# A change to a kernel

A Trainium2 kernel in raw Bass. Each change is traced through the code before it is run; then its result is given, and at the end why.

## The inputs

The reference program's inputs, by name, type and shape:

~~~text
x: float32 [3125, 256]
src: int32 [53125]
dst: int32 [53125]
edge_type_16: int32 [53125]
edge_weight1: float32 [53125, 1]
L0_gnn_W1: float32 [256, 256]
L0_gnn_b1: float32 [256]
L0_gnn_W2: float32 [256, 256]
L0_gnn_b2: float32 [256]
L0_gnn_W3: float32 [256, 256]
L0_gnn_b3: float32 [256]
L0_ffn_Wr: float32 [256, 8]
L0_ffn_br: float32 [8]
L0_ffn_W1: float32 [8, 256, 256]
L0_ffn_b1: float32 [8, 256]
L0_ffn_g1: float32 [8, 256]
L0_ffn_be1: float32 [8, 256]
L0_ffn_m1: float32 [8, 256]
L0_ffn_v1: float32 [8, 256]
L0_ffn_W2: float32 [8, 256, 256]
L0_ffn_b2: float32 [8, 256]
L0_ffn_g2: float32 [8, 256]
L0_ffn_be2: float32 [8, 256]
L0_ffn_m2: float32 [8, 256]
L0_ffn_v2: float32 [8, 256]
L0_ffn_Wo: float32 [8, 256, 256]
L0_ffn_bo: float32 [8, 256]
L1_gnn_weight: float32 [16, 256, 256]
L1_gnn_gate_weight: float32 [16, 256, 1]
L1_ffn_Wr: float32 [256, 8]
L1_ffn_br: float32 [8]
L1_ffn_W1: float32 [8, 256, 512]
L1_ffn_b1: float32 [8, 512]
L1_ffn_W2: float32 [8, 512, 256]
L1_ffn_b2: float32 [8, 256]
L1_ffn_gamma: float32 [256]
L1_ffn_beta: float32 [256]
~~~

## The kernel

This version passes the check below. Parts that the changes do not touch are left out, as marked.

~~~python
from contextlib import ExitStack
import concourse.bass as bass
from concourse import mybir
from concourse.alu_op_type import AluOpType as ALU
F32 = mybir.dt.float32
BF16 = mybir.dt.bfloat16
I32 = mybir.dt.int32
ACT = mybir.ActivationFunctionType
AX_X = mybir.AxisListType.X
P = 128
N_NODES = 3125
N_EDGES = 53125
D = 256
HALVES = D // P
TILES = -(-N_NODES // P)
ROWS = TILES * P
TAIL = N_NODES - (TILES - 1) * P
CHUNK = 5
CHUNKS = TILES // CHUNK
UNITS = -(-CHUNK // 2)
CROWS = CHUNK * P
NH = CROWS // 2
GE = 8
GROUP = GE * P
GROUPS = -(-N_EDGES // GROUP)
GTAIL = N_EDGES - (GROUPS - 1) * GROUP
RING = 4
RELS = 16
E0 = 8
F1 = 512
FT = F1 // P
TOP_K = 2
LN_EPS = 1e-5
BN_EPS = 1e-3
PROLOGUE = 12
FOLLOW = [12, 12, 12, 4, 0]
AGGS = 4
LO = 64
HI = ROWS // LO
BIG = 4096.0
CAPACITY = float(-(-(N_NODES * 5) // (4 * E0)))
class Steps:
    def __init__(self, eng, sem, turn=0, per_turn=0):
        self.eng, self.sem, self.n, self.base, self.per_turn = eng, sem, 0, turn * per_turn, per_turn
    def done(self, ins):
        ins.then_inc(self.sem, 1)
        self.n += 1
        self.eng.wait_ge(self.sem, self.base + self.n)
    def end(self):
        assert self.n == self.per_turn, self.n
def mix_plan(follow):
    if follow > E0:
        return 3, E0 - 1, follow - 3 - (E0 - 1)
    return (3, 0, follow - 3) if follow else (0, 0, 0)
def build(nc, a, out):
    with ExitStack() as ctx:
        _build(nc, a, out, ctx)
def _build(nc, a, out, ctx):
    def sb(name, shape, dt=F32):
        return ctx.enter_context(nc.sbuf_tensor(name, shape, dt))
    def sem(name):
        return ctx.enter_context(nc.semaphore(name))
    gcn_table = [nc.dram_tensor(f"gcn_table{l}", (ROWS, D), F32).ap() for l in range(3)]
    rel_table = nc.dram_tensor("rel_table", (ROWS * RELS, D), F32).ap()
    x_res = sb("x_res", [P, TILES, D])
    xn = sb("xn", [P, TILES, D])
    xt = sb("xt", [P, HALVES, ROWS + P])
    union = sb("union", [P, 10240])
    ring = union[:, 0:8192].rearrange("p (s j f) -> p s j f", s=RING, j=GE)
    onehot = union[:, 8192:10240].rearrange("p (s j w) -> p s j w", s=2, j=GE)
    rows = sb("rows", [P, CHUNK, D])
    xs = sb("xs", [P, HALVES, CROWS])
    stage = union[:, 0:8192].rearrange("p (s r f) -> p s r f", s=2, r=RELS)
    hh = union[:, 0:5120].rearrange("p (s m n) -> p s m n", s=2, m=FT)
    lo1h = union[:, 0:512].bitcast(BF16).rearrange("p (s j w) -> p s j w", s=2, j=GE)
    hi1h = union[:, 512:512 + GE * HI].bitcast(BF16).rearrange("p (s j b t) -> p s j b t", s=2, j=GE, b=2)
    gspread = union[:, 1280:1536].rearrange("p (k q) -> p k q", k=2)
    edge_i = union[:, 2048:6144].bitcast(I32).rearrange("p (k e) -> p k e", k=4)
    edge_f = union[:, 6144:10240].rearrange("p (k e) -> p k e", k=4)
    gw = sb("gw", [P, 3, HALVES, D])
    gb = sb("gb", [P, 3, D])
    weights = sb("weights", [P, 3, E0 * HALVES * D])
    wa, wb, wc = (weights[:, i, :].rearrange("p (e k f) -> p e k f", e=E0, k=HALVES) for i in range(3))
    rw = weights[:, 0:2, :].rearrange("p k (r f) -> p k r f", r=RELS)
    rg = sb("rg", [P, HALVES, RELS])
    s1 = weights[:, 2, 0:2048].rearrange("p (s k f) -> p s k f", s=TOP_K, k=HALVES)
    s2 = weights[:, 2, 2048:4096].rearrange("p (s k f) -> p s k f", s=TOP_K, k=FT)
    ident = sb("ident", [P, P])
    ones = sb("ones", [P, P])
    iota_w = sb("iota_w", [P, P])
    digits = sb("digits", [P, 2, GROUPS, GE], BF16)
    iota_bf = sb("iota_bf", [P, P], BF16)
    zero_bf = sb("zero_bf", [P, P], BF16)
    row_mask = sb("row_mask", [P, TILES])
    zero_f = sb("zero_f", [P, 2])
    dstc = sb("dstc", [P, GROUPS, GE])
    wgtc = sb("wgtc", [P, GROUPS, GE])
    scratch = xn[:, :, :].rearrange("p t f -> p (t f)")
    tmpc = scratch[:, 0:4 * GROUPS * GE].rearrange("p (k g j) -> p k g j", k=4, j=GE)
    tmpci = scratch[:, 1664:1664 + 3 * GROUPS * GE].bitcast(I32).rearrange("p (k g j) -> p k g j", k=3, j=GE)
    h1 = scratch[:, 0:1280].rearrange("p (m n) -> p m n", m=2)
    h2 = scratch[:, 1280:2560].rearrange("p (m n) -> p m n", m=2)
    bob = scratch[:, 2560:4608].rearrange("p (e f) -> p e f", e=E0)
    tmpe = scratch[:, 4096:6144].rearrange("p (k e) -> p k e", k=2)
# ... lines 105 to 134 left out
    sel_i = sb("sel_i", [1, 4], I32)
    mean_t = sb("mean_t", [P, HALVES])
    b1s = union[0:FT, 5120:5376].rearrange("p (s f) -> p s f", s=TOP_K)
    b1c = sb("b1c", [P, TOP_K, FT])
    b2s = union[0:1, 5376:5888].rearrange("p (s f) -> p s f", s=TOP_K)
    wsel = sb("wsel", [P, TOP_K])
    b2m = union[0:1, 5888:6400].rearrange("p (s f) -> p s f", s=2)
    gam = sb("gam", [P, D])
    bet = sb("bet", [P, D])
    ps = ctx.enter_context(nc.psum_tensor("ps", [P, 8, 512], F32))
# ... lines 145 to 147 left out
        sem(n) for n in ("once_steps", "mix_steps", "back_steps", "out_steps"))
# ... lines 149 to 154 left out
    hist_1h, hist_mm, hist_done = sem("hist_1h"), sem("hist_mm"), sem("hist_done")
# ... lines 156 to 168 left out
    y_mm, y_ev = sem("y_mm"), sem("y_ev")
    gelu_done, row_ready, rows_free = sem("gelu_done"), sem("row_ready"), sem("rows_free")
    rout_mm, rout_max, rout_exp, rout_ready = (sem("rout_" + n) for n in ("mm", "max", "exp", "ready"))
    ld_bo = sem("ld_bo")
    bn_tr, bn_var, bn_sd, bn_ready = (sem("bn_" + n) for n in ("tr", "var", "sd", "ready"))
    l1_mm, l1_ev, l2_mm, l2_ev, yo_mm, yo_ev = (sem(n) for n in ("l1_mm", "l1_ev", "l2_mm", "l2_ev", "yo_mm", "yo_ev"))
    xr_copied = sem("xr_copied")
    gate_mm, gate_ready = sem("gate_mm"), sem("gate_ready")
    rel_mm, rel_ev_a, rel_ev_v, rel_out = sem("rel_mm"), sem("rel_ev_a"), sem("rel_ev_v"), [sem("rel_out0"), sem("rel_out1")]
    back_mm, back_ev = sem("back_mm"), sem("back_ev")
    rows_copied, beta_added, fin_scaled = sem("rows_copied"), sem("beta_added"), sem("fin_scaled")
    mean_mm, mean_ev, log_mm, exp_in, exp_out = (sem(n) for n in ("mean_mm", "mean_ev", "log_mm", "exp_in", "exp_out"))
    sel_ready, sel_ld, sel_tr, sel_ev, wsel_in, wsel_mm = (
        sem(n) for n in ("sel_ready", "sel_ld", "sel_tr", "sel_ev", "wsel_in", "wsel_mm"))
    b2_ready, w2_scaled = sem("b2_ready"), sem("w2_scaled")
    hid_mm, hid_ev, fo_mm, fo_ev, fin_ready, out_done = (
        sem(n) for n in ("hid_mm", "hid_ev", "fo_mm", "fo_ev", "fin_ready", "out_done"))
    block = ctx.enter_context(nc.Block())
    @block.sync
    def _(sp):
        for k, name in enumerate(("dst", "src", "edge_type_16")):
            sp.wait_ge(consts, 4)
            sp.dma_start(edge_i[0:GROUPS - 1, k, :],
                         a[name][0:(GROUPS - 1) * GROUP].rearrange("(g e) -> g e", g=GROUPS - 1)).then_inc(ld_edges, 16)
            sp.dma_start(edge_i[GROUPS - 1:GROUPS, k, 0:GTAIL],
                         a[name][(GROUPS - 1) * GROUP:N_EDGES].rearrange("(g e) -> g e", g=1)).then_inc(ld_edges, 16)
# ... lines 195 to 198 left out
        sp.dma_start(x_res[:, 0:TILES - 1, :],
                     a["x"][0:(TILES - 1) * P, :].rearrange("(t p) f -> p t f", p=P)).then_inc(ld_x, 16)
        sp.dma_start(x_res[0:TAIL, TILES - 1, :], a["x"][(TILES - 1) * P:N_NODES, :]).then_inc(ld_x, 16)
        for l in range(3):
            sp.dma_start(gw[:, l, :, :], a[f"L0_gnn_W{l + 1}"].rearrange("(k p) f -> p k f", p=P)).then_inc(ld_gcn, 16)
# ... lines 204 to 213 left out
        for k in range(HALVES):
            sp.dma_start(rg[:, k, :], a["L1_gnn_gate_weight"][:, k * P:(k + 1) * P, :].rearrange("r p o -> p (r o)"),
                         allow_slow_non_contiguous=True).then_inc(ld_rel, 16)
        sp.dma_start(wr1[:, :, :], a["L1_ffn_Wr"].rearrange("(k p) e -> p k e", p=P)).then_inc(ld_mix2, 16)
        sp.dma_start(small[:, 0, :], a["L1_ffn_br"].rearrange("(o e) -> o e", o=1)).then_inc(ld_mix2, 16)
        sp.dma_start(gam[:, :], a["L1_ffn_gamma"].partition_broadcast(P)).then_inc(ld_mix2, 16)
        sp.dma_start(bet[:, :], a["L1_ffn_beta"].partition_broadcast(P)).then_inc(ld_mix2, 16)
        def chunk_out(table, c, src, done):
            sp.dma_start(table[bass.ds(c * CROWS, CROWS), :].rearrange("(u p) f -> p u f", p=P), src).then_inc(done, 16)
        for c in range(CHUNKS):
            sp.wait_ge(ln_row[0], (c + 1) * CHUNK)
            chunk_out(gcn_table[0], c, xn[:, c * CHUNK:(c + 1) * CHUNK, :], table_out[0])
        sp.wait_ge(table_out[0], 16 * CHUNKS)
        sp.wait_ge(tr_mm[0], TILES)
        sp.dma_start(bob[:, :, :], a["L0_ffn_bo"].partition_broadcast(P)).then_inc(ld_bo, 16)
        sp.sem_inc(rows_free, 1)
        for l in range(2):
            with sp.Fori(0, CHUNKS) as c:
                sp.wait_ge(row_ready, c * CHUNK + (l * TILES + CHUNK))
                chunk_out(gcn_table[l + 1], c, rows[:, :, :], table_out[l + 1])
                sp.wait_ge(table_out[l + 1], c * 16 + 16)
                sp.sem_inc(rows_free, 1)
        last = (CHUNKS - 1) * E0
        for e in range(E0):
            for i, used in enumerate((l1_mm, l2_mm)):
                sp.wait_ge(used, (last + e + 1) * 2)
                sp.dma_start(rw[:, i, 2 * e:2 * e + 2, :], a["L1_gnn_weight"][2 * e:2 * e + 2, i * P:(i + 1) * P, :]
                             .rearrange("r p f -> p r f")).then_inc(ld_rel, 16)
        def rel_rows(k, s, n):
            sp.wait_ge(rel_ev_a, k * 4 + 8)
            sp.wait_ge(rel_ev_v, k * 4 + 8)
            sp.dma_start(rel_table[bass.ds(k * P * RELS, P * RELS), :].rearrange("(p r) f -> p r f", r=RELS),
                         stage[:, s, :, :]).then_inc(rel_out[s], 16)
        with sp.Fori(0, TILES // 2) as k2:
            rel_rows(k2 * 2, 0, k2)
            rel_rows(k2 * 2 + 1, 1, k2)
        rel_rows(TILES - 1, 0, TILES // 2)
        sp.wait_ge(sel_ready, 1)
        for s in range(TOP_K):
            e = sp.value_load(sel_i[0:1, s:s + 1], min_val=0, max_val=E0 - 1)
            sp.dma_start(s1[:, s, :, :], a["L1_ffn_W1"][bass.ds(e, 1), :, :]
                         .rearrange("o (k p) f -> p (o k) f", p=P)).then_inc(sel_ld, 16)
            sp.dma_start(s2[:, s, :, :], a["L1_ffn_W2"][bass.ds(e, 1), :, :]
                         .rearrange("o (k p) f -> p (o k) f", p=P)).then_inc(sel_ld, 16)
            sp.dma_start(b1s[:, s, :], a["L1_ffn_b1"][bass.ds(e, 1), :]
                         .rearrange("o (k p) -> (o k) p", p=P)).then_inc(sel_ld, 16)
            sp.dma_start(b2s[:, s, :], a["L1_ffn_b2"][bass.ds(e, 1), :]).then_inc(sel_ld, 16)
        with sp.Fori(0, TILES - 1) as k:
            sp.wait_ge(fin_ready, k + 1)
            sp.dma_start(out[bass.ds(k * P, P), :], x_res[:, k, :]).then_inc(out_done, 16)
        sp.wait_ge(fin_ready, TILES)
        sp.dma_start(out[(TILES - 1) * P:N_NODES, :], x_res[0:TAIL, TILES - 1, :]).then_inc(out_done, 16)
        sp.wait_ge(out_done, 16 * TILES)
    @block.gpsimd
    def _(g):
        g.memset(edge_i[:, 0, :], -1).then_inc(consts, 1)
        g.memset(edge_i[:, 1:4, :], 0).then_inc(consts, 1)
        g.memset(edge_f[:, 3, :], 0.0).then_inc(consts, 1)
        g.memset(x_res[:, TILES - 1, :], 0.0).then_inc(consts, 1)
        g.memset(xt[:, :, ROWS:], 0.0).then_inc(consts, 1)
        g.iota(iota_w[:, :], [[1, P]], base=0, channel_multiplier=0,
               allow_small_or_imprecise_dtypes=True).then_inc(consts, 1)
        g.iota(iota8[:, :], [[1, E0]], base=0, channel_multiplier=0,
               allow_small_or_imprecise_dtypes=True).then_inc(consts, 1)
        g.memset(ones[:, :], 1.0).then_inc(consts, 1)
        g.memset(zero_bf[:, :], 0.0).then_inc(consts, 1)
        g.wait_ge(consts, 8)
        g.affine_select(out=ident[:, :], in_=ones[:, :], compare_op=ALU.is_equal, fill=0.0,
                        base=0, pattern=[[-1, P]], channel_multiplier=1).then_inc(consts, 1)
        g.affine_select(out=row_mask[:, :], in_=ones[:, 0:TILES], compare_op=ALU.is_ge, fill=0.0,
                        base=N_NODES - 1, pattern=[[-P, TILES]], channel_multiplier=-1).then_inc(consts, 1)
        g.memset(zero_f[:, :], 0.0).then_inc(consts, 1)
        for l in range(AGGS):
# ... lines 287 to 291 left out
            if l < 3:
                g.wait_ge(table_out[l], 16 * CHUNKS)
            else:
                g.wait_ge(tr_ev[4], CHUNK + TILES)
                for s in range(2):
                    g.tensor_copy(xr[:, s, :, :], xt[:, :, s * P:(s + 1) * P]).then_inc(xr_copied, 1)
                with g.Fori(1, TILES // 2) as k2:
                    for s in range(2):
                        k = k2 * 2 + s
                        g.wait_ge(rel_mm, (k - 1) * 8)
                        g.tensor_copy(xr[:, s, :, :], xt[:, :, bass.ds(k * P, P)]).then_inc(xr_copied, 1)
                g.wait_ge(rel_mm, (TILES - 2) * 8)
                g.tensor_copy(xr[:, 0, :, :], xt[:, :, ROWS - P:ROWS]).then_inc(xr_copied, 1)
                g.wait_ge(rel_out[0], 16 * (TILES // 2 + 1))
                g.wait_ge(rel_out[1], 16 * (TILES // 2))
# ... lines 307 to 329 left out
    def _(pe):
# ... lines 331 to 333 left out
        for k in range(4):
            pe.wait_ge(edges_f, min(k + 1, 3))
            if k == 3:
                pe.wait_ge(ld_edges, 16 * 8)
# ... lines 338 to 340 left out
            mm.then_inc(edges_tr, 1)
        pe.wait_ge(gstat_ready, 1)
        pe.matmul(ps[:, 4, 0:GROUPS], gspread[0:GROUPS, 0, :], ident[0:GROUPS, 0:GROUPS], start=True, stop=True)
        pe.matmul(ps[:, 5, 0:GROUPS], gspread[0:GROUPS, 1, :], ident[0:GROUPS, 0:GROUPS],
                  start=True, stop=True).then_inc(gspread_mm, 1)
        deg = ps[:, 6, 0:TILES]
        pe.sem_inc(hist_mm, 2)
        pe.matmul(deg, zero_bf[:, :], zero_bf[:, 0:TILES], start=True, stop=False, skip_group_check=True)
        with pe.Fori(0, GROUPS // 2) as i:
            for s in range(2):
                pe.wait_ge(hist_1h, i * 2 + s + 1)
                for j in range(GE):
                    for b in range(2):
                        mm = pe.matmul(deg[b * LO:(b + 1) * LO, :], lo1h[:, s, j, :], hi1h[:, s, j, b, :],
                                       start=False, stop=False, skip_group_check=True)
                mm.then_inc(hist_mm, 1)
        pe.matmul(deg, zero_bf[:, :], zero_bf[:, 0:TILES], start=False, stop=True,
                  skip_group_check=True).then_inc(hist_done, 1)
        def transposes(tile, ready, which, c, first=0):
            for u in range(CHUNK):
                k = c * CHUNK + u
                pe.wait_ge(ready, k + (first + 1))
                pe.wait_ge(tr_ev[which], k + 1)
                for h in range(HALVES):
                    mm = pe.transpose(ps[:, u, h * P:(h + 1) * P], tile(u)[:, h * P:(h + 1) * P], ident[:, :])
                mm.then_inc(tr_mm[which], 1)
        def chunk_row(u):
            return rows[:, u, :]
        pe.wait_ge(plan_ready, 1)
        for c in range(CHUNKS):
            transposes(lambda u: xn[:, c * CHUNK + u, :], ln_row[0], 0, c)
        pe.wait_ge(ld_mix, 16 * (3 * E0 + 12))
        for q in range(2):
            mm = pe.transpose(ps[:, 5, q * 80:(q + 1) * 80], bnp[:, q, :], ident[0:80, 0:80])
        mm.then_inc(bn_tr, 1)
        passes = pe.value_load(npass[0:1, 0:1], min_val=1, max_val=26)
        ordered = pe.value_load(npass[0:1, 1:2], min_val=0, max_val=1)
        pe.wait_ge(ld_gcn, 16 * 6)
        pe.wait_ge(bn_ready, 1)
        def group(l, t, turn, s):
            pe.wait_ge(gathered[l][s], (turn + 1) * (16 * GE))
            pe.wait_ge(onehot_ready[l], t + 1)
            pe.wait_ge(agg_added[l], t + 2)
            for h in range(HALVES):
                for j in range(GE):
                    mm = pe.matmul(ps[:, 7, h * P:(h + 1) * P], ring[:, s, j, h * P:(h + 1) * P],
                                   onehot[:, s % 2, j, :], start=(j == 0), stop=(j == GE - 1))
            mm.then_inc(group_mm[l], 1)
        def groups(l, t0, n):
            with pe.Fori(0, n // RING) as i:
                for s in range(RING):
                    group(l, t0 + i * RING + s, t0 // RING + i, s)
        def y_products(l, c):
            pe.wait_ge(xs_copied, l * CHUNKS + 1 + c)
            pe.wait_ge(tr_ev[l + 1 if l < 2 else 4], c * CHUNK + CHUNK)
            for u in range(CHUNK):
                if u % 2 == 0:
                    pe.wait_ge(y_ev, c * CHUNK + (l * TILES + min(u + 2, CHUNK)))
                for h in range(HALVES):
                    mm = pe.matmul(ps[:, 4 + u // 2, (u % 2) * D:(u % 2 + 1) * D], xs[:, h, u * P:(u + 1) * P],
                                   gw[:, l, h, :], start=(h == 0), stop=(h == 1))
                if u % 2 == 1 or u == CHUNK - 1:
                    mm.then_inc(y_mm, 1)
        def gcn_chunk(l, c, _):
            y_products(l, c)
            transposes(chunk_row, row_ready, l + 1, c, l * TILES)
        def experts_out(t, e):
            pe.wait_ge(l2_ev, t * 2 + 4)
            for u in range(CHUNK):
                if u % 2 == 0:
                    pe.wait_ge(yo_ev, t * CHUNK + min(u + 2, CHUNK))
                for h in range(HALVES):
                    mm = pe.matmul(ps[:, 4 + u // 2, (u % 2) * D:(u % 2 + 1) * D], h2[:, h, u * P:(u + 1) * P],
                                   wc[:, e, h, :], start=(h == 0), stop=(h == 1))
                if u % 2 == 1 or u == CHUNK - 1:
                    mm.then_inc(yo_mm, 1)
        def mix_chunk(l, c, t0):
            before, between, after = mix_plan(t0[2])
            if before:
                group(l, t0[0], t0[1], 0)
            y_products(l, c)
            for n in range(1, before):
                group(l, t0[0] + n, t0[1], n % RING)
            transposes(chunk_row, ln_row[1], 3, c)
            pe.wait_ge(tr_ev[3], c * CHUNK + 2 * CHUNK)
            for u in range(CHUNK):
                at = ps[:, 5, u * E0:(u + 1) * E0]
                pe.matmul(at, ones[0:1, :], br0[:, :], start=True, stop=False)
                for h in range(HALVES):
                    mm = pe.matmul(at, xs[:, h, u * P:(u + 1) * P], wr0[:, h, :], start=False, stop=(h == 1))
            mm.then_inc(rout_mm, 1)
            for e in range(E0):
                t = c * E0 + e
                for m in range(2):
                    pe.wait_ge(l2_ev, t * 2 + m + 1)
                    for n in range(2):
                        for h in range(HALVES):
                            mm = pe.matmul(ps[:, 2 * m + n, 0:NH], wa[:, e, h, m * P:(m + 1) * P],
                                           xs[:, h, n * NH:(n + 1) * NH], start=(h == 0), stop=(h == 1))
                    mm.then_inc(l1_mm, 1)
                if e == 1:
                    pe.wait_ge(rout_max, c + 1)
                if e > 0:
                    experts_out(t - 1, e - 1)
                    if between:
                        n = before + e - 1
                        group(l, t0[0] + n, t0[1] + n // RING, n % RING)
                pe.wait_ge(l1_ev, t * 2 + 2)
                for m in range(2):
                    for n in range(2):
                        for h in range(HALVES):
                            mm = pe.matmul(ps[:, 2 * m + n, 0:NH], wb[:, e, h, m * P:(m + 1) * P],
                                           h1[:, h, n * NH:(n + 1) * NH], start=(h == 0), stop=(h == 1))
                    mm.then_inc(l2_mm, 1)
            experts_out(c * E0 + (E0 - 1), E0 - 1)
            for n in range(before + between, before + between + after):
                group(l, t0[0] + n, t0[1] + n // RING, n % RING)
            transposes(chunk_row, ln_row[2], 4, c)
        def back_chunk(l, c, t0):
            follows = t0[2] > 0
            if follows:
                group(l, t0[0], t0[1], 0)
            pe.wait_ge(xs_copied, l * CHUNKS + 1 + c)
            for u in range(CHUNK):
                pe.wait_ge(tr_ev[5], c * CHUNK + u + 1)
                for h in range(HALVES):
                    mm = pe.transpose(ps[:, u, h * P:(h + 1) * P], xs[:, h, u * P:(u + 1) * P], ident[:, :])
                mm.then_inc(back_mm, 1)
            if follows:
# ... lines 470 to 515 left out
        def rel_products(k, s):
            pe.wait_ge(xr_copied, k + 1)
            for r in range(RELS // 2):
                pe.wait_ge(rel_ev_v if r % 2 else rel_ev_a, k * 4 + r // 2 + 1)
                for h in range(HALVES):
                    mm = pe.matmul(ps[:, (r % 2) * 4 + r // 2, :], xr[:, s, h, :],
                                   rw[:, h, 2 * r:2 * r + 2, :].rearrange("p r f -> p (r f)"),
                                   start=(h == 0), stop=(h == 1))
                mm.then_inc(rel_mm, 1)
# ... lines 525 to 529 left out
        for h in range(HALVES):
            pe.matmul(ps[:, 5 + h, 0:1], ident[:, :], zero_f[:, 0:1], start=True, stop=False, skip_group_check=True)
        stage_of(3, back_chunk)
        for h in range(HALVES):
            mm = pe.matmul(ps[:, 5 + h, 0:1], ident[:, :], zero_f[:, 0:1], start=False, stop=True,
                           skip_group_check=True)
        mm.then_inc(mean_mm, 1)
        pe.wait_ge(mean_ev, 1)
        pe.wait_ge(ld_mix2, 64)
        for h in range(HALVES):
            mm = pe.matmul(ps[0:1, 6, 0:E0], mean_t[:, h:h + 1], wr1[:, h, :], start=(h == 0), stop=(h == 1))
        mm.then_inc(log_mm, 1)
        pe.wait_ge(wsel_in, 1)
        pe.matmul(ps[:, 6, 16:16 + TOP_K], ones[0:1, :], small[:, 8, 0:TOP_K], start=True, stop=True).then_inc(wsel_mm, 1)
        pe.wait_ge(sel_ld, 16 * 4 * TOP_K)
        for s in range(TOP_K):
            mm = pe.transpose(ps[:, 7, s * FT:(s + 1) * FT], b1s[:, s, :], ident[0:FT, 0:FT])
        mm.then_inc(sel_tr, 1)
        pe.wait_ge(sel_ev, 1)
        pe.wait_ge(w2_scaled, TOP_K)
        pe.wait_ge(b2_ready, 1)
        pe.wait_ge(tr_ev[5], CHUNK + TILES)
        with pe.Fori(0, CHUNKS) as c:
            for s in range(TOP_K):
                for f in range(FT):
                    q = s * FT + f
                    pe.wait_ge(hid_ev, (c * TOP_K * FT) + q + 1)
                    for n in range(2):
                        for h in range(HALVES):
                            mm = pe.matmul(ps[:, 2 * (q % 2) + n, 0:NH], s1[:, s, h, f * P:(f + 1) * P],
                                           xt[:, h, bass.ds(c * CROWS + n * NH, NH)], start=(h == 0), stop=(h == 1))
                    mm.then_inc(hid_mm, 1)
            pe.wait_ge(hid_ev, (c + 1) * TOP_K * FT + 2)
            for u in range(CHUNK):
                if u % 2 == 0:
                    pe.wait_ge(fo_ev, c * CHUNK + min(u + 2, CHUNK))
                acc = ps[:, 4 + u // 2, (u % 2) * D:(u % 2 + 1) * D]
                pe.matmul(acc, ones[0:1, :], b2m[:, 1, :], start=True, stop=False)
                for s in range(TOP_K):
                    for f in range(FT):
                        mm = pe.matmul(acc, hh[:, s, f, u * P:(u + 1) * P], s2[:, s, f, :], start=False,
                                       stop=(s == TOP_K - 1 and f == FT - 1))
                if u % 2 == 1 or u == CHUNK - 1:
                    mm.then_inc(fo_mm, 1)
    @block.scalar
    def _(act):
# ... lines 576 to 580 left out
        def evacuate(which, c, dst):
            for u in range(CHUNK):
                k = c * CHUNK + u
                act.wait_ge(tr_mm[which], k + 1)
                act.activation(dst(k, u), ps[:, u, 0:D].rearrange("p (h n) -> p h n", h=HALVES),
                               ACT.Copy).then_inc(tr_ev[which], 1)
        def into_xt(k, u):
            return xt[:, :, bass.ds(k * P, P)]
        def into_xs(k, u):
            return xs[:, :, u * P:(u + 1) * P]
        def ln_sqrt(i, c):
            act.wait_ge(ln_var[i], c + 1)
            act.activation(rstd[:, :], rstd[:, :], ACT.Sqrt).then_inc(ln_sd[i], 1)
        act.wait_ge(deg_in, 1)
        act.activation(dinv[:, :], dinv[:, :], ACT.Sqrt).then_inc(deg_sd, 1)
        act.wait_ge(ln_var[0], CHUNKS)
        act.activation(rstd0[:, :], rstd0[:, :], ACT.Sqrt).then_inc(ln_sd[0], 1)
        with act.Fori(0, CHUNKS) as c:
# ... lines 599 to 601 left out
        for l in range(2):
            with act.Fori(0, CHUNKS) as c:
                for u in range(CHUNK):
                    k = c * CHUNK + u
                    act.wait_ge(y_ev, k + (l * TILES + CHUNK + 1))
                    act.activation(rows[:, u, :], rows[:, u, :], ACT.Gelu_apprx_tanh).then_inc(gelu_done, 1)
                evacuate(l + 1, c, into_xt)
        with act.Fori(0, CHUNKS) as c:
# ... lines 610 to 628 left out
        def rel_evac(k, s):
            for r in range(0, RELS // 2, 2):
                act.wait_ge(rel_mm, k * 8 + r + 1)
                for q in range(2):
                    rel = 2 * r + q
                    ins = act.activation(stage[:, s, rel, :], ps[:, r // 2, q * D:(q + 1) * D], ACT.Copy,
                                         scale=gates[:, k, rel:rel + 1])
                ins.then_inc(rel_ev_a, 1)
# ... lines 637 to 644 left out
        with act.Fori(0, CHUNKS) as c:
            ln_sqrt(3, c)
            for u in range(CHUNK):
                k = c * CHUNK + u
                act.wait_ge(ln_row[3], k + 1)
                act.activation(rows[:, u, :], xn[:, k, :], ACT.Copy).then_inc(rows_copied, 1)
            evacuate(5, c, into_xt)
            act.wait_ge(mean_mm, c + 1)
# ... lines 653 to 656 left out
        act.activation(small[:, 9, 0:1], small[:, 9, 0:1], ACT.Exp).then_inc(exp_out, 1)
        act.wait_ge(sel_ev, 1)
        def hidden(c, with_sqrt):
            for s in range(TOP_K):
                for f in range(FT):
                    q = s * FT + f
                    if with_sqrt and q == FT:
                        ln_sqrt(4, c - 1)
                    act.wait_ge(hid_mm, c * (TOP_K * FT) + q + 1)
                    act.activation(hh[:, s, f, :].rearrange("p (n w) -> p n w", n=2),
                                   ps[:, 2 * (q % 2):2 * (q % 2) + 2, 0:NH], ACT.Gelu,
                                   bias=b1c[:, s, f:f + 1]).then_inc(hid_ev, 1)
# ... lines 669 to 673 left out
    def _(v):
        once = Steps(v, once_steps)
# ... lines 676 to 688 left out
        once.done(v.tensor_tensor(tmpe[0:GROUPS, 1, :], tmpe[0:GROUPS, 0, :], dst_rows, ALU.add))
        once.done(v.tensor_reduce(gstat[0:GROUPS, 0:1], tmpe[0:GROUPS, 1, :], AX_X, ALU.min))
        once.done(v.tensor_reduce(gstat[0:GROUPS, 1:2], dst_rows, AX_X, ALU.max))
        once.done(v.tensor_tensor(gstat[0:GROUPS, 2:3], gstat[0:GROUPS, 1:2], gstat[0:GROUPS, 0:1], ALU.subtract))
        v.tensor_scalar(gspread[0:GROUPS, 0, :], ones[0:GROUPS, :], gstat[0:GROUPS, 0:1], None, ALU.mult)
        v.tensor_scalar(gspread[0:GROUPS, 1, :], ones[0:GROUPS, :], gstat[0:GROUPS, 2:3], None,
                        ALU.mult).then_inc(gstat_ready, 1)
        def column(k):
            return ps[:, k, 0:GROUPS * GE].rearrange("p (j g) -> p g j", j=GE)
        v.wait_ge(edges_tr, 4)
        once.done(v.tensor_copy(dstc[:, :, :], column(0)))
        once.done(v.tensor_copy(tmpci[:, 2, :, :], dstc[:, :, :]))
        v.tensor_scalar(tmpci[:, 0, :, :], tmpci[:, 2, :, :], LO - 1, None, ALU.bitwise_and)
        once.done(v.tensor_scalar(tmpci[:, 1, :, :], tmpci[:, 2, :, :], LO.bit_length() - 1, None,
                                  ALU.arith_shift_right))
        v.tensor_copy(iota_bf[:, :], iota_w[:, :])
        once.done(v.tensor_copy(digits[:, :, :, :], tmpci[:, 0:2, :, :]))
        iota_lo = iota_bf[:, 0:LO].unsqueeze(1).to_broadcast([P, GE, LO])
        iota_hi = iota_bf[:, 0:HI].rearrange("p (t b) -> p b t", b=2).unsqueeze(1).to_broadcast([P, GE, 2, TILES])
        with v.Fori(0, GROUPS // 2) as i:
            for s in range(2):
                n = i * 2 + s
                v.wait_ge(hist_mm, n + 1)
                v.tensor_tensor(lo1h[:, s, :, :], digits[:, 0, n, :].unsqueeze(2).to_broadcast([P, GE, LO]),
                                iota_lo, ALU.is_equal)
                v.tensor_tensor(hi1h[:, s, :, :, :],
                                digits[:, 1, n, :].unsqueeze(2).unsqueeze(3).to_broadcast([P, GE, 2, TILES]),
                                iota_hi, ALU.is_equal).then_inc(hist_1h, 1)
        def row_moments(steps, src, c, st=stats[:, :, :], hf=half[:, :]):
            v.memset(hf, 0.0)
            for u in range(CHUNK):
                ins = v.bn_stats(st[:, u, :], src[:, c * CHUNK + u, :])
            steps.done(ins)
        def row_variance(steps, i, st=stats[:, :, :], mn=mean[:, :], var=rstd[:, :], hf=half[:, :]):
            v.tensor_tensor(mn, st[:, :, 1], st[:, :, 4], ALU.add)
            v.tensor_tensor(var, st[:, :, 2], st[:, :, 5], ALU.add)
            steps.done(v.tensor_tensor(hf, st[:, :, 1], st[:, :, 4], ALU.subtract))
            v.tensor_scalar(mn, mn, 0.5, None, ALU.mult)
            v.tensor_scalar(var, var, 1.0 / D, LN_EPS, ALU.mult, ALU.add)
            steps.done(v.scalar_tensor_tensor(out=hf, in0=hf, scalar=0.25, in1=hf, op0=ALU.mult, op1=ALU.mult))
            v.tensor_tensor(var, var, hf, ALU.add).then_inc(ln_var[i], 1)
        def one_over_sd(steps, i, c):
            v.wait_ge(ln_sd[i], c + 1)
            steps.done(v.reciprocal(rstd[:, :], rstd[:, :]))
        def normalise(i, c, dst):
            for u in range(CHUNK):
                k = c * CHUNK + u
                v.tensor_scalar(dst(k, u), x_res[:, k, :], mean[:, u:u + 1], rstd[:, u:u + 1],
                                ALU.subtract, ALU.mult).then_inc(ln_row[i], 1)
        def into_xn(k, u):
            return xn[:, k, :]
        def into_rows(k, u):
            return rows[:, u, :]
        v.wait_ge(ld_x, 32)
        for c in range(CHUNKS):
# ... lines 744 to 746 left out
            if c == 0:
                v.wait_ge(hist_done, 1)
                v.tensor_scalar(dinv[:, :], ps[:, 6, 0:TILES], 1.0, None, ALU.add).then_inc(deg_in, 1)
        v.wait_ge(deg_sd, 1)
        once.done(v.reciprocal(dinv[:, :], dinv[:, :]))
# ... lines 752 to 760 left out
        once.done(v.scalar_tensor_tensor(out=idx_rel[:, 0:GROUPS, :], in0=src_f[:, :, :], scalar=float(RELS),
                                         in1=column(2), op0=ALU.mult, op1=ALU.add))
# ... lines 763 to 779 left out
        once.done(v.tensor_copy(bnc[:, :, :, :].rearrange("p q n e -> p (q n e)"), ps[:, 5, 0:160]))
        v.tensor_scalar(bn_s[:, :, :], bnc[:, :, 4, :], BN_EPS, None, ALU.add).then_inc(bn_var, 1)
        v.wait_ge(bn_sd, 1)
        once.done(v.reciprocal(bn_s[:, :, :], bn_s[:, :, :]))
# ... lines 784 to 789 left out
        def onehots(l, n, t, s):
            v.wait_ge(group_mm[l], t + 2)
            if l < 3:
                ins = v.tensor_tensor(onehot[:, s % 2, :, :], rel_dst[:, n, :].unsqueeze(2).to_broadcast([P, GE, P]),
                                      iota_w[:, :].unsqueeze(1).to_broadcast([P, GE, P]), ALU.is_equal)
            else:
                for j in range(GE):
                    ins = v.tensor_scalar(onehot[:, s % 2, j, :], iota_w[:, :], rel_dst[:, n, j:j + 1],
                                          wgtc[:, n, j:j + 1], ALU.is_equal, ALU.mult)
            ins.then_inc(onehot_ready[l], 1)
        def add(l, n, t):
            first = v.value_load(base_i[0:1, bass.ds(n, 1)], min_val=0, max_val=ROWS)
            v.wait_ge(group_mm[l], t + 4)
            v.wait_ge(agg_added[l], t + 2)
            window = xt[:, :, bass.ds(first, P)]
            v.tensor_tensor(window, ps[:, 7, 0:D].rearrange("p (h n) -> p h n", h=HALVES),
                            window, ALU.add).then_inc(agg_added[l], 1)
        def set_window(l, m):
            v.wait_ge(pass_base[l], m * 3 + 1)
            v.tensor_copy(base_i[:, :], base_f[:, :]).then_inc(pass_base[l], 1)
            v.tensor_tensor(rel_dst[:, :, :], dstc[:, :, :],
                            base_f[:, :].unsqueeze(2).to_broadcast([P, GROUPS, GE]),
                            ALU.subtract).then_inc(pass_base[l], 1)
        def groups(l, turns, m):
            with v.Fori(0, turns) as i:
                for s in range(RING):
                    v.wait_ge(pass_base[l], m * 3 + 3)
                    onehots(l, i * RING + s, m * GROUPS + i * RING + s, s)
                    add(l, i * RING + s, m * GROUPS + i * RING + s)
        def prepare(l, t0, n):
            if not isinstance(t0, int) or t0 + n < GROUPS:
                onehots(l, t0 + n, t0 + n, n)
        def one_group(l, t0, n):
            prepare(l, t0, n + 1)
            add(l, t0 + n, t0 + n)
        def copy_sums(l, c):
            v.tensor_copy(xs[:, :, :], xt[:, :, bass.ds(c * CROWS, CROWS)]).then_inc(xs_copied, 1)
        def layer_row(l, c, u):
            k = c * CHUNK + u
            v.wait_ge(y_mm, c * UNITS + (l * CHUNKS * UNITS + u // 2 + 1))
            v.scalar_tensor_tensor(out=rows[:, u, :], in0=ps[:, 4 + u // 2, (u % 2) * D:(u % 2 + 1) * D],
                                   scalar=dinv[:, bass.ds(k, 1)], in1=gb[:, l, :],
                                   op0=ALU.mult, op1=ALU.add).then_inc(y_ev, 1)
        def gcn_chunk(l, c, _):
            v.wait_ge(tr_ev[l + 1], c * CHUNK + CHUNK)
            v.wait_ge(rows_free, c + (l * CHUNKS + 1))
            copy_sums(l, c)
            for u in range(CHUNK):
                layer_row(l, c, u)
            for u in range(CHUNK):
                k = c * CHUNK + u
                v.wait_ge(gelu_done, k + (l * TILES + 1))
                v.tensor_scalar(rows[:, u, :], rows[:, u, :], dinv[:, bass.ds(k, 1)], None,
                                ALU.mult).then_inc(row_ready, 1)
        def mix_chunk(l, c, first):
# ... lines 845 to 854 left out
            for u in range(CHUNK):
                k = c * CHUNK + u
                v.wait_ge(y_ev, k + (l * TILES + CHUNK + 1))
                v.tensor_tensor(x_res[:, k, :], x_res[:, k, :], rows[:, u, :], ALU.add).then_inc(gcn_added, 1)
            if before:
                add(l, t0 + 1, t0 + 1)
# ... lines 861 to 937 left out
        def stage_of(l, chunk):
# ... lines 939 to 963 left out
            with v.Else():
                with v.Fori(0, passes) as m:
                    set_window(l, m)
                    groups(l, GROUPS // RING, m)
                    v.tensor_scalar(base_f[:, :], base_f[:, :], float(P), float(ROWS), ALU.add,
                                    ALU.min).then_inc(pass_base[l], 1)
                with v.Fori(0, CHUNKS) as c:
                    v.wait_ge(agg_added[l], passes * GROUPS + 2)
# ... lines 972 to 982 left out
        def rel_evac(k, s):
            for r in range(1, RELS // 2, 2):
                v.wait_ge(rel_mm, k * 8 + r + 1)
                for q in range(2):
                    rel = 2 * r + q
                    ins = v.tensor_scalar(stage[:, s, rel, :], ps[:, 4 + r // 2, q * D:(q + 1) * D],
                                          gates[:, k, rel:rel + 1], None, ALU.mult)
                ins.then_inc(rel_ev_v, 1)
# ... lines 991 to 1002 left out
        stage_of(3, back_chunk)
        v.wait_ge(mean_mm, CHUNKS + 1)
        v.tensor_scalar(mean_t[:, :], ps[:, 5:5 + HALVES, 0], 1.0 / N_NODES, None, ALU.mult).then_inc(mean_ev, 1)
        v.wait_ge(log_mm, 1)
        def row(i, n=E0, at=0):
            return small[:, i, at:at + n]
        def softmax(i):
            once.done(v.tensor_reduce(row(2, 1), row(1), AX_X, ALU.max))
            v.tensor_scalar(row(1), row(1), row(2, 1), None, ALU.subtract).then_inc(exp_in, 1)
            v.wait_ge(exp_out, i + 1)
            once.done(v.tensor_reduce(row(2, 1), row(1), AX_X, ALU.add))
            once.done(v.reciprocal(row(2, 1), row(2, 1)))
            once.done(v.tensor_scalar(row(1), row(1), row(2, 1), None, ALU.mult))
# ... lines 1016 to 1018 left out
        once.done(v.reciprocal(row(3), row(3)))
        once.done(v.tensor_scalar(row(3), row(3), CAPACITY, None, ALU.mult))
        once.done(v.tensor_tensor(row(1), row(1), row(3), ALU.mult))
        softmax(1)
        v.tensor_scalar(row(6), iota8[:, :], -1.0, float(E0), ALU.mult, ALU.add)
        for s in range(TOP_K):
            once.done(v.tensor_reduce(row(4, 1, s), row(1), AX_X, ALU.max))
            once.done(v.tensor_scalar(row(5), row(1), row(4, 1, s), None, ALU.is_equal))
            once.done(v.tensor_tensor(row(5), row(5), row(6), ALU.mult))
            once.done(v.tensor_reduce(row(7, 1), row(5), AX_X, ALU.max))
            once.done(v.tensor_scalar(row(7, 1, 1 + s), row(7, 1), -1.0, float(E0), ALU.mult, ALU.add))
            once.done(v.tensor_scalar(row(5), iota8[:, :], row(7, 1, 1 + s), -2.0, ALU.is_equal, ALU.mult))
            once.done(v.tensor_tensor(row(1), row(1), row(5), ALU.add))
        v.tensor_copy(sel_i[:, 0:TOP_K], row(7, TOP_K, 1)).then_inc(sel_ready, 1)
        v.tensor_tensor(row(9, 1), row(4, 1, 1), row(4, 1, 0), ALU.subtract).then_inc(exp_in, 1)
        v.wait_ge(exp_out, 3)
        once.done(v.tensor_scalar(row(10, 1), row(9, 1), 1.0, None, ALU.add))
        once.done(v.reciprocal(row(8, 1), row(10, 1)))
        v.tensor_tensor(row(8, 1, 1), row(8, 1), row(9, 1), ALU.mult).then_inc(wsel_in, 1)
        v.wait_ge(wsel_in, 1)
        v.wait_ge(wsel_mm, 1)
        once.done(v.tensor_copy(wsel[:, :], ps[:, 6, 16:16 + TOP_K]))
        v.wait_ge(sel_ld, 16 * 4 * TOP_K)
        v.wait_ge(sel_tr, 1)
        v.tensor_copy(b1c[:, :, :].rearrange("p s f -> p (s f)"), ps[:, 7, 0:TOP_K * FT]).then_inc(sel_ev, 1)
        for s in range(TOP_K):
            w = s2[:, s, :, :].rearrange("p k f -> p (k f)")
            v.tensor_scalar(w, w, wsel[:, s:s + 1], None, ALU.mult).then_inc(w2_scaled, 1)
        once.done(v.tensor_scalar(b2m[:, 0, :], b2s[:, 0, :], wsel[0:1, 0:1], None, ALU.mult))
        v.scalar_tensor_tensor(out=b2m[:, 1, :], in0=b2s[:, 1, :], scalar=wsel[0:1, 1:2], in1=b2m[:, 0, :],
                               op0=ALU.mult, op1=ALU.add).then_inc(b2_ready, 1)
        with v.Fori(0, CHUNKS) as c:
            steps = Steps(v, out_steps, c, 4)
            for u in range(CHUNK):
                k = c * CHUNK + u
                v.wait_ge(fo_mm, c * UNITS + u // 2 + 1)
                v.tensor_tensor(xn[:, k, :], ps[:, 4 + u // 2, (u % 2) * D:(u % 2 + 1) * D], xn[:, k, :],
                                ALU.add).then_inc(fo_ev, 1)
# ... lines 1057 to 1071 left out
_INS = ["x", "src", "dst", "edge_type_16", "edge_weight1",
# ... lines 1073 to 1077 left out
def kernel(**inputs):
# ... lines 1079 to 1083 left out
    for name in _INS:
        arr = np.ascontiguousarray(inputs[name])
        arrays["in_" + name] = arr
        aps[name] = nc.dram_tensor("in_" + name, arr.shape, mybir.dt.from_np(arr.dtype), kind="ExternalInput").ap()
    result = nc.dram_tensor("result", (N_NODES, D), F32, kind="ExternalOutput").ap()
# ... lines 1089 to 1092 left out
~~~

## The check

Each version is built for the chip and then run in the instruction-level simulator with its race detector on. The run must end, and the outputs must be finite and agree with the reference within bounds. A version can fail by a data race, a semaphore race, a deadlock, NaN or inf, wrong values, a read of memory that it has not written, or a refusal by the build. The simulator fills memory that was never written with NaN and refuses most reads of bytes that still belong to an earlier tile.

## Change 1, to the kernel above

~~~diff
--- before.py
+++ after.py
@@ -35,8 +35,6 @@
 PROLOGUE = 12
 FOLLOW = [12, 12, 12, 4, 0]
 AGGS = 4
-LO = 64
-HI = ROWS // LO
 BIG = 4096.0
 CAPACITY = float(-(-(N_NODES * 5) // (4 * E0)))
 class Steps:
@@ -52,6 +50,9 @@
     if follow > E0:
         return 3, E0 - 1, follow - 3 - (E0 - 1)
     return (3, 0, follow - 3) if follow else (0, 0, 0)
+def streamed(c, n):
+    real = N_NODES - (CHUNKS - 1) * CROWS if isinstance(c, int) and c == CHUNKS - 1 else CROWS
+    return min(NH, real - n * NH)
 def build(nc, a, out):
     with ExitStack() as ctx:
         _build(nc, a, out, ctx)
@@ -72,9 +73,10 @@
     xs = sb("xs", [P, HALVES, CROWS])
     stage = union[:, 0:8192].rearrange("p (s r f) -> p s r f", s=2, r=RELS)
     hh = union[:, 0:5120].rearrange("p (s m n) -> p s m n", s=2, m=FT)
-    lo1h = union[:, 0:512].bitcast(BF16).rearrange("p (s j w) -> p s j w", s=2, j=GE)
-    hi1h = union[:, 512:512 + GE * HI].bitcast(BF16).rearrange("p (s j b t) -> p s j b t", s=2, j=GE, b=2)
-    gspread = union[:, 1280:1536].rearrange("p (k q) -> p k q", k=2)
+    lo1h = union[:, 0:1024].bitcast(BF16).rearrange("p (s w j) -> p s w j", s=2, j=GE)
+    hi1h = union[:, 1024:1024 + GE * TILES].bitcast(BF16).rearrange("p (s w j) -> p s w j", s=2, j=GE)
+    values = rows[:, 0:2, :].bitcast(BF16).rearrange("p u (w j) -> p (u w) j", j=GE)
+    gspread = union[:, 1536:1792].rearrange("p (k q) -> p k q", k=2)
     edge_i = union[:, 2048:6144].bitcast(I32).rearrange("p (k e) -> p k e", k=4)
     edge_f = union[:, 6144:10240].rearrange("p (k e) -> p k e", k=4)
     gw = sb("gw", [P, 3, HALVES, D])
@@ -89,7 +91,6 @@
     ones = sb("ones", [P, P])
     iota_w = sb("iota_w", [P, P])
     digits = sb("digits", [P, 2, GROUPS, GE], BF16)
-    iota_bf = sb("iota_bf", [P, P], BF16)
     zero_bf = sb("zero_bf", [P, P], BF16)
     row_mask = sb("row_mask", [P, TILES])
     zero_f = sb("zero_f", [P, 2])
@@ -178,8 +179,8 @@
     back_mm, back_ev = sem("back_mm"), sem("back_ev")
     rows_copied, beta_added, fin_scaled = sem("rows_copied"), sem("beta_added"), sem("fin_scaled")
     mean_mm, mean_ev, log_mm, exp_in, exp_out = (sem(n) for n in ("mean_mm", "mean_ev", "log_mm", "exp_in", "exp_out"))
-    sel_ready, sel_ld, sel_tr, sel_ev, wsel_in, wsel_mm = (
-        sem(n) for n in ("sel_ready", "sel_ld", "sel_tr", "sel_ev", "wsel_in", "wsel_mm"))
+    sel_ready, sel_ld1, sel_ld2, sel_tr, sel_ev, wsel_in, wsel_mm = (
+        sem(n) for n in ("sel_ready", "sel_ld1", "sel_ld2", "sel_tr", "sel_ev", "wsel_in", "wsel_mm"))
     b2_ready, w2_scaled = sem("b2_ready"), sem("w2_scaled")
     hid_mm, hid_ev, fo_mm, fo_ev, fin_ready, out_done = (
         sem(n) for n in ("hid_mm", "hid_ev", "fo_mm", "fo_ev", "fin_ready", "out_done"))
@@ -249,15 +250,16 @@
             rel_rows(k2 * 2 + 1, 1, k2)
         rel_rows(TILES - 1, 0, TILES // 2)
         sp.wait_ge(sel_ready, 1)
-        for s in range(TOP_K):
-            e = sp.value_load(sel_i[0:1, s:s + 1], min_val=0, max_val=E0 - 1)
+        chosen = [sp.value_load(sel_i[0:1, s:s + 1], min_val=0, max_val=E0 - 1) for s in range(TOP_K)]
+        for s, e in enumerate(chosen):
             sp.dma_start(s1[:, s, :, :], a["L1_ffn_W1"][bass.ds(e, 1), :, :]
-                         .rearrange("o (k p) f -> p (o k) f", p=P)).then_inc(sel_ld, 16)
+                         .rearrange("o (k p) f -> p (o k) f", p=P)).then_inc(sel_ld1, 16)
+            sp.dma_start(b1s[:, s, :], a["L1_ffn_b1"][bass.ds(e, 1), :]
+                         .rearrange("o (k p) -> (o k) p", p=P)).then_inc(sel_ld1, 16)
+        for s, e in enumerate(chosen):
             sp.dma_start(s2[:, s, :, :], a["L1_ffn_W2"][bass.ds(e, 1), :, :]
-                         .rearrange("o (k p) f -> p (o k) f", p=P)).then_inc(sel_ld, 16)
-            sp.dma_start(b1s[:, s, :], a["L1_ffn_b1"][bass.ds(e, 1), :]
-                         .rearrange("o (k p) -> (o k) p", p=P)).then_inc(sel_ld, 16)
-            sp.dma_start(b2s[:, s, :], a["L1_ffn_b2"][bass.ds(e, 1), :]).then_inc(sel_ld, 16)
+                         .rearrange("o (k p) f -> p (o k) f", p=P)).then_inc(sel_ld2, 16)
+            sp.dma_start(b2s[:, s, :], a["L1_ffn_b2"][bass.ds(e, 1), :]).then_inc(sel_ld2, 16)
         with sp.Fori(0, TILES - 1) as k:
             sp.wait_ge(fin_ready, k + 1)
             sp.dma_start(out[bass.ds(k * P, P), :], x_res[:, k, :]).then_inc(out_done, 16)
@@ -350,9 +352,8 @@
             for s in range(2):
                 pe.wait_ge(hist_1h, i * 2 + s + 1)
                 for j in range(GE):
-                    for b in range(2):
-                        mm = pe.matmul(deg[b * LO:(b + 1) * LO, :], lo1h[:, s, j, :], hi1h[:, s, j, b, :],
-                                       start=False, stop=False, skip_group_check=True)
+                    mm = pe.matmul(deg, lo1h[:, s, :, j], hi1h[:, s, :, j], start=False, stop=False,
+                                   skip_group_check=True)
                 mm.then_inc(hist_mm, 1)
         pe.matmul(deg, zero_bf[:, :], zero_bf[:, 0:TILES], start=False, stop=True,
                   skip_group_check=True).then_inc(hist_done, 1)
@@ -435,8 +436,8 @@
                     pe.wait_ge(l2_ev, t * 2 + m + 1)
                     for n in range(2):
                         for h in range(HALVES):
-                            mm = pe.matmul(ps[:, 2 * m + n, 0:NH], wa[:, e, h, m * P:(m + 1) * P],
-                                           xs[:, h, n * NH:(n + 1) * NH], start=(h == 0), stop=(h == 1))
+                            mm = pe.matmul(ps[:, 2 * m + n, 0:streamed(c, n)], wa[:, e, h, m * P:(m + 1) * P],
+                                           xs[:, h, n * NH:n * NH + streamed(c, n)], start=(h == 0), stop=(h == 1))
                     mm.then_inc(l1_mm, 1)
                 if e == 1:
                     pe.wait_ge(rout_max, c + 1)
@@ -449,8 +450,8 @@
                 for m in range(2):
                     for n in range(2):
                         for h in range(HALVES):
-                            mm = pe.matmul(ps[:, 2 * m + n, 0:NH], wb[:, e, h, m * P:(m + 1) * P],
-                                           h1[:, h, n * NH:(n + 1) * NH], start=(h == 0), stop=(h == 1))
+                            mm = pe.matmul(ps[:, 2 * m + n, 0:streamed(c, n)], wb[:, e, h, m * P:(m + 1) * P],
+                                           h1[:, h, n * NH:n * NH + streamed(c, n)], start=(h == 0), stop=(h == 1))
                     mm.then_inc(l2_mm, 1)
             experts_out(c * E0 + (E0 - 1), E0 - 1)
             for n in range(before + between, before + between + after):
@@ -541,13 +542,10 @@
         mm.then_inc(log_mm, 1)
         pe.wait_ge(wsel_in, 1)
         pe.matmul(ps[:, 6, 16:16 + TOP_K], ones[0:1, :], small[:, 8, 0:TOP_K], start=True, stop=True).then_inc(wsel_mm, 1)
-        pe.wait_ge(sel_ld, 16 * 4 * TOP_K)
+        pe.wait_ge(sel_ld1, 16 * 2 * TOP_K)
         for s in range(TOP_K):
             mm = pe.transpose(ps[:, 7, s * FT:(s + 1) * FT], b1s[:, s, :], ident[0:FT, 0:FT])
         mm.then_inc(sel_tr, 1)
-        pe.wait_ge(sel_ev, 1)
-        pe.wait_ge(w2_scaled, TOP_K)
-        pe.wait_ge(b2_ready, 1)
         pe.wait_ge(tr_ev[5], CHUNK + TILES)
         with pe.Fori(0, CHUNKS) as c:
             for s in range(TOP_K):
@@ -559,6 +557,8 @@
                             mm = pe.matmul(ps[:, 2 * (q % 2) + n, 0:NH], s1[:, s, h, f * P:(f + 1) * P],
                                            xt[:, h, bass.ds(c * CROWS + n * NH, NH)], start=(h == 0), stop=(h == 1))
                     mm.then_inc(hid_mm, 1)
+            pe.wait_ge(w2_scaled, TOP_K)
+            pe.wait_ge(b2_ready, 1)
             pe.wait_ge(hid_ev, (c + 1) * TOP_K * FT + 2)
             for u in range(CHUNK):
                 if u % 2 == 0:
@@ -698,22 +698,18 @@
         v.wait_ge(edges_tr, 4)
         once.done(v.tensor_copy(dstc[:, :, :], column(0)))
         once.done(v.tensor_copy(tmpci[:, 2, :, :], dstc[:, :, :]))
-        v.tensor_scalar(tmpci[:, 0, :, :], tmpci[:, 2, :, :], LO - 1, None, ALU.bitwise_and)
-        once.done(v.tensor_scalar(tmpci[:, 1, :, :], tmpci[:, 2, :, :], LO.bit_length() - 1, None,
-                                  ALU.arith_shift_right))
-        v.tensor_copy(iota_bf[:, :], iota_w[:, :])
+        v.tensor_scalar(tmpci[:, 0, :, :], tmpci[:, 2, :, :], P - 1, None, ALU.bitwise_and)
+        once.done(v.tensor_scalar(tmpci[:, 1, :, :], tmpci[:, 2, :, :], 7, None, ALU.arith_shift_right))
+        v.tensor_copy(values[:, :, :], iota_w[:, :].unsqueeze(2).to_broadcast([P, P, GE]))
         once.done(v.tensor_copy(digits[:, :, :, :], tmpci[:, 0:2, :, :]))
-        iota_lo = iota_bf[:, 0:LO].unsqueeze(1).to_broadcast([P, GE, LO])
-        iota_hi = iota_bf[:, 0:HI].rearrange("p (t b) -> p b t", b=2).unsqueeze(1).to_broadcast([P, GE, 2, TILES])
         with v.Fori(0, GROUPS // 2) as i:
             for s in range(2):
                 n = i * 2 + s
                 v.wait_ge(hist_mm, n + 1)
-                v.tensor_tensor(lo1h[:, s, :, :], digits[:, 0, n, :].unsqueeze(2).to_broadcast([P, GE, LO]),
-                                iota_lo, ALU.is_equal)
-                v.tensor_tensor(hi1h[:, s, :, :, :],
-                                digits[:, 1, n, :].unsqueeze(2).unsqueeze(3).to_broadcast([P, GE, 2, TILES]),
-                                iota_hi, ALU.is_equal).then_inc(hist_1h, 1)
+                v.tensor_tensor(lo1h[:, s, :, :], digits[:, 0, n, :].unsqueeze(1).to_broadcast([P, P, GE]),
+                                values[:, :, :], ALU.is_equal)
+                v.tensor_tensor(hi1h[:, s, :, :], digits[:, 1, n, :].unsqueeze(1).to_broadcast([P, TILES, GE]),
+                                values[:, 0:TILES, :], ALU.is_equal).then_inc(hist_1h, 1)
         def row_moments(steps, src, c, st=stats[:, :, :], hf=half[:, :]):
             v.memset(hf, 0.0)
             for u in range(CHUNK):
@@ -1038,9 +1034,9 @@
         v.wait_ge(wsel_in, 1)
         v.wait_ge(wsel_mm, 1)
         once.done(v.tensor_copy(wsel[:, :], ps[:, 6, 16:16 + TOP_K]))
-        v.wait_ge(sel_ld, 16 * 4 * TOP_K)
         v.wait_ge(sel_tr, 1)
         v.tensor_copy(b1c[:, :, :].rearrange("p s f -> p (s f)"), ps[:, 7, 0:TOP_K * FT]).then_inc(sel_ev, 1)
+        v.wait_ge(sel_ld2, 16 * 2 * TOP_K)
         for s in range(TOP_K):
             w = s2[:, s, :, :].rearrange("p k f -> p (k f)")
             v.tensor_scalar(w, w, wsel[:, s:s + 1], None, ALU.mult).then_inc(w2_scaled, 1)
~~~

### Trace

**1. The diff, hunk by hunk.**
- Constants: `LO`, `HI` go. `streamed(c, n)` is added.
- Views: `lo1h` is now `union` 0:1024, `hi1h` 1024:1224, `gspread` 1536:1792. `values` is a bf16 view of `rows[:, 0:2, :]`. `iota_bf` goes.
- Semaphores: `sel_ld` becomes `sel_ld1` and `sel_ld2`.
- Sync: both expert indices are loaded first, then s1/b1s, then s2/b2s.
- PE histogram: one 128-row matmul per j into bank 6.
- PE mixture: the widths of the l1 and l2 matmuls in banks 0-3 become `streamed(c, n)`.
- PE tail: waits on `sel_ld1`. The `sel_ev` wait is removed; `w2_scaled` and `b2_ready` move below the hidden products.
- Vector: digits are split at 7 bits, `values` is built, and one-hots get the layout `[w, j]`.
- Vector tail: `sel_ld` is dropped before `b1c`, and `sel_ld2` is awaited before the s2 scaling.

**2. View shapes.** TILES = 25, ROWS = 3200, GROUPS = 52.
- `lo1h`: 1024 fp32 words are 2048 bf16 = 2 × 128 × 8.
- `hi1h`: 200 words are 400 bf16 = 2 × 25 × 8, ending at word 1224.
- `gspread` starts at 1536 and ends at 1792, below `edge_i` at 2048. None of these printed views overlap.
- `values`: [P, 2, 512] bf16 with j=8 gives w=64 per u. The u stride 512 equals 64 × 8, so `(u w)` merges to 128 rows of 8.

SBUF use falls by `iota_bf`; no sum is needed.

**3. Who writes `values` before its first read?** `v.tensor_copy(values[:, :, :], iota_w...to_broadcast([P, P, GE]))` writes value w at `[w, j]`. The next vector instruction, the `digits` copy, goes through `once.done`, which waits for its completion. The Trainium skill describes the Vector queue as strict FIFO and warns that a consumer directly behind an unsignalled writer can read stale. Here a whole instruction and a completion wait lie between writer and reader. `iota_w` comes from GpSimd through `consts`; the vector is already behind `edges_tr`, whose transposes use `ident`, issued after `g.wait_ge(consts, 8)`. Eight increments of the nine first instructions exclude one, but that one is the ninth, the memset of `zero_bf`, because GpSimd's compute increments arrive in order. The old `iota_bf` copy read `iota_w` at the same point, and the vector's own opening waits are left out, so nothing about that read has moved.

**4. Does another user of `rows` collide?** The printed writers of `rows` are `layer_row` and later vector code, ACT's Gelu behind `y_ev`, and ACT's copy behind `ln_row[3]`. Sync reads it behind `row_ready`. All follow the histogram loop in the vector's program. No printed access falls inside the window.

**5. Digit arithmetic.** For dst 3124: low = 3124 & 127 = 52, high = 24, so the count lands in `deg[52, 24]`, node 24·128 + 52 = 3124. For dst 130: low 2, high 1. A pad dst of -1 gives low 127 and high -1; `values[:, 0:TILES]` holds 0..24, so its `hi1h` row is all zero. Integers up to 127 are exact in bf16. Both one-hots read `values` and `digits` with j innermost and lengths that match: 128 × 8 and 25 × 8.

**6. Histogram matmul and slots.** `lo1h[:, s, :, j]` is [128, 128] with step 8, and `hi1h[:, s, :, j]` is [128, 25] with step 8. The output `deg` is [128, 25], so shapes agree. The opening matmul with `start=True` writes zeros and sets bits on all 128 partitions × 25 columns, so every `start=False` product adds.

Slots: `hist_mm` starts at 2. n=0 waits for 1, n=1 for 2, n=2 for 3, meaning group 0 is done. n=26 waits for 27, so 25 groups are done (0..24). n=51 waits for 52, so 50 groups are done (0..49). Slot n % 2 is free each time. `hist_1h` is signalled by the second one-hot; the first is earlier on the same FIFO engine.

**7. Does `ring` overwrite `lo1h` too early?** GpSimd waits `table_out[0]` before the gathers, which needs `ln_row[0]`. ACT's square root for that needs `ln_var[0]` at CHUNKS, and the vector waits `hist_done` at c=0. Lines 287-291 are left out. The larger `lo1h` still lies inside the `ring` range already governed by that chain.

**8. `streamed` widths.** With CROWS = 640 the last chunk holds 3125 − 2560 = 565 real rows. `streamed(4, 0)` = 320 and `streamed(4, 1)` = 245. All integer c below 4 and any register c give 320. Both output and moving slices use the same width, inside one bank (512 fp32).

**9. Are PSUM columns 245..319 of banks 1 and 3 then read unwritten?** ACT's evacuation lines are left out and unchanged, so presumably they still read 0:NH. In chunks 0-3 the same matmuls wrote columns 0:320. Transposes between chunks write 0:256. So before chunk 4 every one of those cells holds a finite product or transpose. `start=True` on 0:245 clears the bank's bits, not its data; the Trainium skill states unwritten bytes of the zero region stay readable by ScalarE and VectorE. `transposes` already depends on this: its second half clears the bits of the first before ACT reads both. A read refusal does not follow.

**10. Can the stale columns reach a result?** They are local columns 565..639, global rows 3125..3199. Expert matmuls do not mix moving columns, so stale input stays in those columns of `h1` and `h2`, then in pad rows of `x_res`. Sources are below 3125, and output takes `x_res[0:TAIL]`. The mean over rows is in left-out `back_chunk` lines; pad rows already held nonzero bias-driven values with normalisation, and `row_mask` exists with 1 only for rows ≤ 3124. Finite times 0 stays 0. No wrong value follows from printed lines.

**11. Split loads.** `sel_ld1` receives s1 and b1s for two experts: 4 × 16 = 64, awaited as 16·2·2 = 64. `sel_ld2` likewise gets 64 from s2 and b2s. Only full totals are awaited, so partial completions cannot satisfy them. PE reads `b1s` and `s1` after `sel_ld1`. The vector reads `s2` and `b2s` after `sel_ld2`. Its `b1c` copy needs only bank 7, behind `sel_tr`. Both value loads follow `sel_ready`.

**12. Removed PE waits: bank conflict?** After `sel_tr`, PE enters hidden products in banks 0-3 while the vector may read bank 7 for `b1c`, or bank 6 for `wsel`. Banks differ. The earlier readers of banks 0-3 are covered by `pe.wait_ge(tr_ev[5], CHUNK + TILES)`. The bias `b1c` is read only by ACT, which keeps `act.wait_ge(sel_ev, 1)`.

The second products write banks 4, 5 and 6. They follow `w2_scaled` ≥ 2 and `b2_ready`, which the vector raises after its bank 6 and 7 reads. `s2` and `b2m` are read there too, so scaling is ordered before them.

**13. Cycle?** ACT needs `sel_ev` (vector), which needs `sel_tr` (PE, issued before the hidden loop). The vector then needs only `sel_ld2`, from Sync. PE q=2 waits for `hid_ev` from ACT, which is free to run. `w2_scaled` and `b2_ready` keep constant thresholds in later trips, already met. No cycle. `hh` (union 0:5120) does not cover `b1s` or `b2s` (5120 up), so an earlier hidden stage cannot damage them.

**14. Weighing.** No certain fault was found. The riskiest new access is the full-width read of banks 1 and 3 after 245-column matmuls. It is closed by the earlier 0:320 products in chunks 0-3 and by column independence. Residual risk lies in left-out mixture lines and in the unseen mask. The forecast is a pass.

Verdict before the run: it passes the check (chance of passing: 84 in 100).

### Result

The version passed the check.

## Why change 1 passed

A near version was refused by the build:

~~~text
AssertionError: ran out of SBUF while allocating tensor gam (dt.float32[128, 256]); need 1024B, have 312B (base=229032, top=229344)
  line 1085, in kernel: build(nc, aps, result)
  line 57, in build: _build(nc, a, out, ctx)
  line 142, in _build: gam = sb("gam", [P, D])
  line 60, in sb: return ctx.enter_context(nc.sbuf_tensor(name, shape, dt))
~~~

From that version to this one (the hunks that bear on the fault; 4 others are left out):

~~~diff
--- before.py
+++ after.py
@@ -75,4 +76,5 @@
     lo1h = union[:, 0:1024].bitcast(BF16).rearrange("p (s w j) -> p s w j", s=2, j=GE)
     hi1h = union[:, 1024:1024 + GE * TILES].bitcast(BF16).rearrange("p (s w j) -> p s w j", s=2, j=GE)
+    values = rows[:, 0:2, :].bitcast(BF16).rearrange("p u (w j) -> p (u w) j", j=GE)
     gspread = union[:, 1536:1792].rearrange("p (k q) -> p k q", k=2)
     edge_i = union[:, 2048:6144].bitcast(I32).rearrange("p (k e) -> p k e", k=4)
@@ -90,5 +92,4 @@
     iota_w = sb("iota_w", [P, P])
     digits = sb("digits", [P, 2, GROUPS, GE], BF16)
-    values = sb("values", [P, P, GE], BF16)
     zero_bf = sb("zero_bf", [P, P], BF16)
     row_mask = sb("row_mask", [P, TILES])
~~~

The place where it could most easily have broken is SBUF space. The new one-hot layout compares against a table `values` of 128 × 8 bf16, which is 2048 B per partition, while dropping `iota_bf` gives back only 256 B.

The near version made the table its own tensor, `sb("values", [P, P, GE], BF16)`. Its build stopped at `gam`: 1024 B needed, 312 B left, with `bet` (another 1024 B) still to come. The rule is the allocator's limit, top=229344, from the message.

This version uses `values = rows[:, 0:2, :].bitcast(BF16)...`: 2 × 256 fp32 words are the same 2048 B, inside a tensor that already exists. At `gam` 312 + 2048 = 2360 B are then free, and roughly 300 B remain after `gam` and `bet`. The version before the change, with `iota_bf`, would have had only a few tens of bytes left.

The alias is sound in the printed code. The vector engine reads `values` only in the histogram loop. Every printed writer of `rows` comes later: `layer_row` follows on the same engine, behind its wait on `hist_done`, and ACT's Gelu waits for `y_ev`. The digits copy behind the table's writer ends in `once.done` before the first comparison.

The other risk is the 245-column product of the last chunk. Earlier chunks wrote columns 0:320, so a full-width read would meet finite data; that read is not printed.

The trace in hindsight. The forecast was right. Steps 2 to 4 decided it: `values` fills 2048 B of `rows`, is written before its first read, and meets no printed user of `rows` during the histogram. Step 2's remark that SBUF use falls by `iota_bf` is right, 256 B, though it did not say how little room a separate table would have had. Steps 9 and 10 rested on left-out lines: the width ACT reads, and how `back_chunk` treats pad rows. Step 7 left GpSimd's lines open, and step 3 the vector's opening waits. The pass settles these doubts for the simulator only; a chip run is not run.

To carry over. When a lookup table grows in a kernel whose SBUF is nearly full, add its bytes per partition against the room left for the last allocations; if it is laid over an existing tensor, check that its last read precedes that tensor's first write.
